# A change to a kernel

A Trainium2 kernel in Tile for eight cores. Each change is traced through the code before it is run; then its result is given, and at the end why.

## The inputs

From the reference program:

~~~python
kernel_name = 'mk_seq_preln_d1_jaxref_r4_123956'
~~~

The reference program's inputs, by name, type and shape, before any split over the cores:

~~~text
L0_attn_hidden_states: bfloat16 [2, 2048, 256]
L0_attn_Wq: bfloat16 [256, 256]
L0_attn_bq: bfloat16 [256]
L0_attn_Wqa: bfloat16 [256, 16]
L0_attn_bqa: bfloat16 [16]
L0_attn_Wk: bfloat16 [256, 256]
L0_attn_bk: bfloat16 [256]
L0_attn_Wka: bfloat16 [256, 16]
L0_attn_bka: bfloat16 [16]
L0_attn_Wt: bfloat16 [256, 256]
L0_attn_bt: bfloat16 [256]
L0_ffn_norm_weight: bfloat16 [256]
L0_ffn_router_w: bfloat16 [8, 256]
L0_ffn_sw1: bfloat16 [256, 1024]
L0_ffn_sb1: bfloat16 [1024]
L0_ffn_sw2: bfloat16 [1024, 256]
L0_ffn_sb2: bfloat16 [256]
L0_ffn_ew1: bfloat16 [8, 256, 1024]
L0_ffn_eb1: bfloat16 [8, 1024]
L0_ffn_ew2: bfloat16 [8, 1024, 256]
L0_ffn_eb2: bfloat16 [8, 256]
~~~

## The kernel

This version passes the check below.

~~~python
from contextlib import ExitStack
from concourse import mybir
from concourse.replica_groups import get_cc_xor_peer_info
import concourse.bass as bass
bf = mybir.dt.bfloat16
f32 = mybir.dt.float32
i16 = mybir.dt.int16
i32 = mybir.dt.int32
u32 = mybir.dt.uint32
ALU = mybir.AluOpType
ACT = mybir.ActivationFunctionType
AX = mybir.AxisListType
ENG = mybir.EngineType
def input_shard_spec():
    return {"L0_attn_hidden_states": ("core_a", ("core_b", "hbm"), None)}
def kernel(tc, ins, outs):
    nc = tc.nc
    out = outs[0]
    G = [list(range(8))]
    V, S, P, T = nc.vector, nc.scalar, nc.gpsimd, nc.tensor
    pid = V.partition_id()
    b4 = V.snap((pid // 4) * 4, min_val=0, max_val=4)
    x_in = ins["L0_attn_hidden_states"]
    def after(late, early):
        tc.add_manual_dep(late.ins, early.ins.name,
                          mybir.DependencyInfo(mybir.DependencyClass.Sync, mybir.DependencyReason.DATA), reason="pace")
    with ExitStack() as es:
        cp = es.enter_context(tc.sbuf_pool(name="const", bufs=1))
        wp = es.enter_context(tc.sbuf_pool(name="wts", bufs=1))
        sp = es.enter_context(tc.sbuf_pool(name="work", bufs=1))
        rp = es.enter_context(tc.sbuf_pool(name="rot", bufs=2))
        r4 = es.enter_context(tc.sbuf_pool(name="rot4", bufs=3))
        pacc = es.enter_context(tc.psum_pool(name="pacc", bufs=1))
        pmm = es.enter_context(tc.psum_pool(name="pmm", bufs=4))
        psm = es.enter_context(tc.psum_pool(name="psm", bufs=2))
        es.enter_context(tc.manual_schedule(engines={ENG.PE, ENG.SP, ENG.DVE, ENG.Activation, ENG.Pool}))
        def mm(shape, dt=f32):
            return pmm.tile(shape, dt, name="mm", tag="mm")
        def sm(shape, dt=f32):
            return psm.tile(shape, dt, name="sm", tag="sm")
        def wt(name, shape):
            return wp.tile(shape, bf, name=name)
        bj = cp.tile([128, 9], f32, name="bj")
        V.memset(bj[:], 0.0)
        V.tensor_copy(bj[:, 8:9], bj[:, bass.ds(b4, 1)])
        kd = "(k p) n -> p k n"
        xb = sp.tile([128, 4, 256], bf, name="xb")
        xsrc = x_in[0].rearrange("(p a) d -> p a d", a=4)
        Wq, Wk, Wt_ = wt("Wq", [128, 2, 256]), wt("Wk", [128, 2, 256]), wt("Wt", [128, 2, 256])
        Wqa, Wka = wt("Wqa", [128, 2, 16]), wt("Wka", [128, 2, 16])
        nc.sync.dma_start(out=xb[:, 0:2], in_=xsrc[:, 0:2])
        nc.scalar.dma_start(out=Wq[:], in_=ins["L0_attn_Wq"][:, :].rearrange(kd, p=128))
        nc.sync.dma_start(out=xb[:, 2:4], in_=xsrc[:, 2:4])
        nc.scalar.dma_start(out=Wqa[:], in_=ins["L0_attn_Wqa"][:, :].rearrange(kd, p=128))
        nc.sync.dma_start(out=Wk[:], in_=ins["L0_attn_Wk"][:, :].rearrange(kd, p=128))
        vecs = wt("vecs", [128, 4, 2])
        nc.sync.dma_start(out=Wka[:], in_=ins["L0_attn_Wka"][:, :].rearrange(kd, p=128))
        for i, n in enumerate(("L0_attn_bq", "L0_attn_bk", "L0_ffn_norm_weight", "L0_attn_bt")):
            nc.sync.dma_start(out=vecs[:, i], in_=ins[n][:].rearrange("(k p) -> p k", p=128))
        nc.sync.dma_start(out=Wt_[:], in_=ins["L0_attn_Wt"][:, :].rearrange(kd, p=128))
        rw, rows = wt("rw", [8, 256]), wt("rows", [1, 3, 256])
        nc.sync.dma_start(out=rw[:], in_=ins["L0_ffn_router_w"][:, :])
        for i, n in enumerate(("L0_attn_bq", "L0_attn_bt", "L0_ffn_sb2")):
            nc.sync.dma_start(out=rows[:, i], in_=ins[n][:].unsqueeze(0))
        sb1, eb1, eb2 = wt("sb1", [128, 8]), wt("eb1", [128, 8, 8]), wt("eb2", [8, 256])
        sw1, sw2 = wt("sw1", [128, 2, 1024]), wt("sw2", [128, 8, 256])
        w2r = "(p m) n -> p m n"
        ew1 = [wt(f"ew1_{e}", [128, 2, 1024]) for e in range(8)]
        ew2 = [wt(f"ew2_{e}", [128, 8, 256]) for e in range(8)]
        def load_big(t, src, gate):
            after(nc.sync.dma_start(out=t[:], in_=src), gate)
        def load_expert(e, which, gate):
            if which == 1:
                load_big(ew1[e], ins["L0_ffn_ew1"][e].rearrange(kd, p=128), gate)
            else:
                load_big(ew2[e], ins["L0_ffn_ew2"][e].rearrange(w2r, m=8), gate)
        onesb = cp.tile([128, 128], bf, name="onesb")
        P.memset(onesb[:], 1.0)
        identb = cp.tile([128, 128], bf, name="identb")
        P.affine_select(out=identb[:], in_=onesb[:], compare_op=ALU.is_equal, fill=0.0, base=0,
                        pattern=[[-1, 128]], channel_multiplier=1)
        cneg = cp.tile([128, 256], bf, name="cneg")
        P.memset(cneg[:], -1.0 / 256.0)
        Cm = cp.tile([128, 2, 256], bf, name="Cm")
        P.affine_select(out=Cm[:], in_=cneg[:].unsqueeze(1).to_broadcast([128, 2, 256]), compare_op=ALU.not_equal,
                        fill=255.0 / 256.0, base=0, pattern=[[128, 2], [-1, 256]], channel_multiplier=1)
        expo = cp.tile([128, 4], f32, name="expo")
        P.memset(expo[:], -0.5)
        onesf = cp.tile([128, 128], f32, name="onesf")
        P.memset(onesf[:], 1.0)
        warm = cp.tile([128, 1], f32, name="warm")
        S.activation(warm[:], onesb[:, 0:1], ACT.Exp)
        st = sp.tile([128, 4, 6], f32, name="st")
        mv = sp.tile([128, 4, 2], f32, name="mv")
        rs1 = sp.tile([128, 4], f32, name="rs1")
        xT = sp.tile([128, 2, 512], bf, name="xT")
        def tr_w(W):
            pt = mm([128, 2, 256], bf)
            for ki in range(2):
                for ko in range(2):
                    T.transpose(pt[:, ko, ki * 128:(ki + 1) * 128], W[:, ki, ko * 128:(ko + 1) * 128], identb[:])
            return pt
        def center(W, transposed):
            pt = mm([128, 2, 256])
            for j in range(2):
                for k in range(2):
                    if transposed:
                        T.matmul(pt[:, j], lhsT=W[:, k, j * 128:(j + 1) * 128], rhs=Cm[:, k], start=(k == 0), stop=(k == 1))
                    else:
                        T.matmul(pt[:, j], lhsT=Cm[:, k, j * 128:(j + 1) * 128], rhs=W[:, k], start=(k == 0), stop=(k == 1))
            return pt
        def wtile(name):
            return wp.tile([128, 2, 256], bf, name=name)
        def proj(Wc, a, pt):
            for k in range(2):
                T.matmul(pt[:], lhsT=xT[:, k, a * 128:(a + 1) * 128], rhs=Wc[:, k], start=(k == 0), stop=(k == 1))
        def stats(a):
            V.bn_stats(out=st[:, a], in_=xb[:, a])
            V.bn_aggr(out=mv[:, a], in_=st[:, a])
        def xT_half(h):
            pt = mm([128, 2, 256], bf)
            for a in range(2):
                for k in range(2):
                    T.transpose(pt[:, k, a * 128:(a + 1) * 128], xb[:, 2 * h + a, k * 128:(k + 1) * 128], identb[:])
            return pt
        def warm_pe(n):
            pt = mm([128, 128])
            for _ in range(n):
                T.matmul(pt[:], lhsT=onesb[:], rhs=onesb[:], start=True, stop=True)
        warm_pe(17)
        p0 = xT_half(0)
        S.copy(xT[:, :, 0:256], p0[:])
        pWqT = center(Wq, True)
        WqTc = wtile("WqTc")
        S.copy(WqTc[:], pWqT[:])
        p1 = xT_half(1)
        ve1 = sp.tile([128, 4], f32, name="ve1")
        def bn(a):
            V.bn_stats(out=st[:, a], in_=xb[:, a])
        def ag(a):
            V.bn_aggr(out=mv[:, a], in_=st[:, a])
        bn(0)
        bn(1)
        ag(0)
        bn(2)
        ag(1)
        bn(3)
        ag(2)
        ag(3)
        V.tensor_scalar(out=ve1[:], in0=mv[:, :, 1], scalar1=1e-5, scalar2=None, op0=ALU.add)
        P.tensor_tensor(out=rs1[:], in0=ve1[:], in1=expo[:], op=ALU.pow)
        V.tensor_copy(xT[:, :, 256:512], p1[:])
        hm0 = cp.tile([128, 2, 16], f32, name="hm0")
        hm = cp.tile([128, 2, 16], f32, name="hm")
        P.affine_select(out=hm0[:], in_=onesf[:, :32].rearrange("p (k h) -> p k h", k=2), compare_op=ALU.is_ge, fill=0.0, base=0,
                        pattern=[[128, 2], [-16, 16]], channel_multiplier=1)
        P.affine_select(out=hm[:], in_=hm0[:], compare_op=ALU.is_ge, fill=0.0, base=15,
                        pattern=[[-128, 2], [16, 16]], channel_multiplier=-1)
        warm_pe(3)
        pf = sm([128, 2, 16])
        for ki in range(2):
            for ko in range(2):
                T.matmul(pf[:, ki], lhsT=WqTc[:, ko, ki * 128:(ki + 1) * 128], rhs=Wqa[:, ko], start=(ko == 0), stop=(ko == 1))
        Wqq = sp.tile([128, 2, 16], bf, name="Wqq")
        V.tensor_scalar(out=Wqq[:], in0=pf[:], scalar1=0.25, scalar2=None, op0=ALU.mult)
        pWqc = center(Wq, False)
        Wqc = wtile("Wqc")
        S.copy(Wqc[:], pWqc[:])
        triu = cp.tile([128, 128], bf, name="triu")
        P.affine_select(out=triu[:], in_=onesb[:], compare_op=ALU.is_gt, fill=0.0, base=0,
                        pattern=[[1, 128]], channel_multiplier=-1)
        iot = cp.tile([128, 1024], i16, name="iot")
        P.iota(iot[:], pattern=[[1, 1024]], base=0, channel_multiplier=0)
        io8 = cp.tile([128, 8, 8], f32, name="io8")
        P.iota(io8[:], pattern=[[0, 8], [1, 8]], base=0, channel_multiplier=0, allow_small_or_imprecise_dtypes=True)
        def score_mm(LT, W):
            ps = sm([128, 4, 16])
            for a in range(4):
                for k in range(2):
                    T.matmul(ps[:, a], lhsT=LT[:, k, a * 128:(a + 1) * 128], rhs=W[:, k], start=(k == 0), stop=(k == 1))
            return ps
        def b4h(ap):
            return ap.unsqueeze(1).to_broadcast([128, 4, 16])
        def soft_max(ps, tag, fill1, fill2, fill3):
            sc = sp.tile([128, 4, 16], f32, name="sc" + tag)
            V.tensor_tensor(out=sc[:], in0=ps[:], in1=rs1[:].unsqueeze(2).to_broadcast([128, 4, 16]), op=ALU.mult)
            m16 = sp.tile([128, 16], bf, name="m16" + tag)
            V.tensor_reduce(out=m16[:], in_=sc[:].rearrange("p a h -> p h a"), axis=AX.X, op=ALU.max)
            pT = sm([16, 128], bf)
            T.transpose(pT[:], m16[:], identb[:])
            fill1()
            nm = sp.tile([16, 1], f32, name="nm" + tag)
            V.tensor_reduce(out=nm[:], in_=pT[:], axis=AX.X, op=ALU.max, negate=True)
            mb = sp.tile([16, 128], bf, name="mb" + tag)
            V.tensor_scalar(out=mb[:], in0=onesb[:16, :], scalar1=nm[:], scalar2=None, op0=ALU.mult)
            pa = sm([128, 2, 3, 16])
            T.matmul(pa[:, :, 2], lhsT=mb[:], rhs=identb[:16, :16].unsqueeze(1).to_broadcast([16, 2, 16]), start=True, stop=True)
            fill2()
            d = sp.tile([128, 4, 16], f32, name="d" + tag)
            V.tensor_tensor(out=d[:], in0=sc[:], in1=b4h(pa[:, 0, 2]), op=ALU.add)
            E = sp.tile([128, 4, 16], bf, name="E" + tag)
            S.activation(E[:], d[:], ACT.Exp)
            fill3()
            return E, pa
        def pool_send(E, pa, tok, tag):
            for j in range(2):
                for a in range(4):
                    T.matmul(pa[:, j, 0], lhsT=tok[:, a, j * 128:(j + 1) * 128], rhs=E[:, a], start=(a == 0), stop=(a == 3))
            for a in range(4):
                T.matmul(pa[:, :, 1], lhsT=onesb[:], rhs=E[:, a].unsqueeze(1).to_broadcast([128, 2, 16]), start=(a == 0), stop=(a == 3))
            t = sp.tile([128, 2, 3, 16], f32, name="t" + tag)
            V.tensor_tensor(out=t[:], in0=pa[:], in1=hm[:].unsqueeze(2).to_broadcast([128, 2, 3, 16]), op=ALU.mult)
            pay = sp.tile([128, 6], f32, name="pay" + tag)
            V.tensor_reduce(out=pay[:], in_=t[:].rearrange("p k j h -> p (k j) h"), axis=AX.X, op=ALU.add)
            al = sp.tile([128, 8, 6], f32, name="al" + tag)
            with tc.collective(replica_groups=G, shared_outs=[al[:]], sems=1) as cc:
                (recv,) = cc.sems
                inc = cc.remote_dma_broadcast_einops(al[:], pay[:], remote_sem=recv, repeat="R p f -> S p R f")
                cc.wait_inc(recv, inc, acquire=[al[:]])
            return al
        def combine(al, tag):
            my = al[:, bass.ds(b4, 4), :].rearrange("p r (k j) -> p r k j", k=2)
            M = sp.tile([128, 2], f32, name="M" + tag)
            first = V.tensor_reduce(out=M[:], in_=my[:, :, :, 2].rearrange("p r k -> p k r"), axis=AX.X, op=ALU.min)
            F = sp.tile([128, 4, 2], f32, name="F" + tag)
            V.tensor_tensor(out=F[:], in0=M[:].unsqueeze(1).to_broadcast([128, 4, 2]), in1=my[:, :, :, 2], op=ALU.subtract)
            F2 = sp.tile([128, 4, 2], f32, name="F2" + tag)
            S.activation(F2[:], F[:], ACT.Exp)
            W = sp.tile([128, 4, 2, 2], f32, name="W" + tag)
            V.tensor_tensor(out=W[:], in0=my[:, :, :, 0:2], in1=F2[:].unsqueeze(3).to_broadcast([128, 4, 2, 2]), op=ALU.mult)
            R = sp.tile([128, 2, 2], f32, name="R" + tag)
            V.tensor_reduce(out=R[:], in_=W[:].rearrange("p r k j -> p k j r"), axis=AX.X, op=ALU.add)
            pr = sp.tile([128, 2], f32, name="pr" + tag)
            ri = sp.tile([128, 2], f32, name="ri" + tag)
            V.reciprocal(ri[:], R[:, :, 1])
            V.tensor_tensor(out=pr[:], in0=R[:, :, 0], in1=ri[:], op=ALU.mult)
            return pr, first
        Qt = sp.tile([128, 4, 256], bf, name="Qt")
        Kt = sp.tile([128, 4, 256], bf, name="Kt")
        Wkc = wtile("Wkc")
        def evac_tok(eng, dst, a, pt):
            if eng is S:
                S.activation(dst[:, a], pt[:], ACT.Copy, scale=rs1[:, a:a + 1])
            else:
                V.tensor_scalar(out=dst[:, a], in0=pt[:], scalar1=rs1[:, a:a + 1], scalar2=None, op0=ALU.mult)
        ps = score_mm(xT, Wqq)
        def tok_tile(Wc, dst, a, eng):
            pt = mm([128, 256])
            proj(Wc, a, pt)
            return lambda: evac_tok(eng, dst, a, pt)
        def fills(Wc, dst):
            late = []
            def f1():
                tok_tile(Wc, dst, 0, S)()
            def f2():
                late.append(tok_tile(Wc, dst, 1, S))
                late.append(tok_tile(Wc, dst, 2, V))
                late.append(tok_tile(Wc, dst, 3, S))
            def f3():
                for f in late:
                    f()
            return f1, f2, f3
        Eq, paq = soft_max(ps, "q", *fills(Wqc, Qt))
        alq = pool_send(Eq, paq, Qt, "q")
        pWkc = center(Wk, False)
        S.copy(Wkc[:], pWkc[:])
        vecf = cp.tile([128, 4, 2], f32, name="vecf")
        V.tensor_copy(vecf[:], vecs[:])
        Wka25 = sp.tile([128, 2, 16], f32, name="Wka25")
        V.tensor_scalar(out=Wka25[:], in0=Wka[:], scalar1=0.25, scalar2=None, op0=ALU.mult)
        Wkab = sp.tile([128, 2, 16], f32, name="Wkab")
        V.tensor_tensor(out=Wkab[:], in0=Wka25[:], in1=vecf[:, 0].unsqueeze(2).to_broadcast([128, 2, 16]), op=ALU.mult)
        kT = sp.tile([128, 2, 512], bf, name="kT")
        for j in range(2):
            pt = mm([128, 512])
            for k in range(2):
                T.matmul(pt[:], lhsT=Wkc[:, k, j * 128:(j + 1) * 128], rhs=xT[:, k], start=(k == 0), stop=(k == 1))
            (S.copy if j == 0 else V.tensor_copy)(kT[:, j], pt[:])
        pr1, g1 = combine(alq, "q")
        after(nc.sync.dma_start(out=sb1[:], in_=ins["L0_ffn_sb1"][:].rearrange("(p m) -> p m", m=8)), g1)
        after(nc.sync.dma_start(out=eb2[:], in_=ins["L0_ffn_eb2"][:, :]), g1)
        load_big(sw1, ins["L0_ffn_sw1"][:, :].rearrange(kd, p=128), g1)
        load_big(sw2, ins["L0_ffn_sw2"][:, :].rearrange(w2r, m=8), g1)
        Wa = sp.tile([128, 2, 16], bf, name="Wa")
        for k in range(2):
            V.scalar_tensor_tensor(out=Wa[:, k], in0=Wka25[:, k], scalar=pr1[:, k:k + 1], in1=Wkab[:, k], op0=ALU.mult, op1=ALU.add)
        qT = sp.tile([128, 2, 512], bf, name="qT")
        for k in range(2):
            pt = mm([128, 512], bf)
            for a in range(4):
                T.transpose(pt[:, a * 128:(a + 1) * 128], Qt[:, a, k * 128:(k + 1) * 128], identb[:])
            S.activation(qT[:, k], pt[:], ACT.Identity, bias=vecf[:, 0, k:k + 1])
        warm_pe(8)
        ps = score_mm(kT, Wa)
        pq = sp.tile([128, 2], f32, name="pq")
        V.tensor_tensor(out=pq[:], in0=pr1[:], in1=vecf[:, 0], op=ALU.add)
        x1p = [pacc.tile([128, 2, 256], f32, name=f"x1p{h}") for h in range(2)]
        def x1(a):
            return x1p[a // 2][:, a % 2]
        def acc_mm(a, lhsT, rhs, start=False, stop=False):
            T.matmul(x1(a), lhsT=lhsT, rhs=rhs, start=start, stop=stop, skip_group_check=True)
        Ek, pak = soft_max(ps, "k", *fills(Wkc, Kt))
        alk = pool_send(Ek, pak, Kt, "k")
        sb1f = cp.tile([128, 8], f32, name="sb1f")
        P.tensor_copy(sb1f[:], sb1[:])
        eoS = []
        for i in range(2):
            t = sp.tile([128, 2, 512], bf, name=f"eoS{i}")
            P.memset(t[:], 0.0)
            eoS.append(t)
        ev = sp.tile([128, 4, 7, 256], bf, name="ev")
        P.memset(ev[:], 0.0)
        WqT, WtT = wtile("WqT"), wtile("WtT")
        p = tr_w(Wt_)
        S.copy(WtT[:], p[:])
        prw = sm([128, 2, 8], bf)
        for k in range(2):
            T.transpose(prw[:, k], rw[:, k * 128:(k + 1) * 128], identb[:8, :8])
        Rf = sp.tile([128, 2, 8], f32, name="Rf")
        V.tensor_tensor(out=Rf[:], in0=prw[:], in1=vecf[:, 2].unsqueeze(2).to_broadcast([128, 2, 8]), op=ALU.mult)
        def split(dst, src):
            V.tensor_copy(dst[:, :, 0:8], src)
            V.tensor_tensor(out=dst[:, :, 8:16], in0=src, in1=dst[:, :, 0:8], op=ALU.subtract)
        RH = sp.tile([128, 2, 16], bf, name="RH")
        split(RH, Rf[:])
        for a in range(4):
            acc_mm(a, identb[:], xb[:, a], start=(a % 2 == 0))
            acc_mm(a, identb[:], Qt[:, a])
            for i in range(2):
                acc_mm(a, onesb[0:1, :], rows[:, i])
        p = tr_w(Wq)
        def hl_mm(dst, l0, l1, W):
            for i, (k, o) in enumerate(((0, 0), (1, 0), (0, 8), (1, 8))):
                T.matmul(dst, lhsT=(l0, l1)[k], rhs=W[:, k, o:o + 8], start=(i == 0), stop=(i == 3))
        pwr = sm([128, 2, 8])
        for j in range(2):
            hl_mm(pwr[:, j], WtT[:, 0, j * 128:(j + 1) * 128], WtT[:, 1, j * 128:(j + 1) * 128], RH)
        warm_pe(8)
        def s48(name):
            return sp.tile([128, 4, 8], f32, name=name)
        def s4(name):
            return sp.tile([128, 4], f32, name=name)
        def bc(ap):
            return ap.unsqueeze(2).to_broadcast([128, 4, 8])
        def be(ap):
            return ap.unsqueeze(1).to_broadcast([128, 4, 8])
        pr2, g2 = combine(alk, "k")
        S.copy(WqT[:], p[:])
        load_expert(0, 1, g2)
        after(nc.sync.dma_start(out=eb1[:], in_=ins["L0_ffn_eb1"][:, :].rearrange("e (p m) -> p e m", m=8)), g2)
        load_expert(0, 2, g2)
        for e in range(1, 8):
            load_expert(e, 1, g2)
            load_expert(e, 2, g2)
        pk = sp.tile([128, 2], f32, name="pk")
        for k in range(2):
            V.tensor_scalar(out=pk[:, k:k + 1], in0=pr2[:, k:k + 1], scalar1=vecf[:, 1, k:k + 1], scalar2=pq[:, k:k + 1],
                            op0=ALU.add, op1=ALU.mult)
        Wts = sp.tile([128, 2, 256], bf, name="Wts")
        for k in range(2):
            V.tensor_scalar(out=Wts[:, k], in0=Wt_[:, k], scalar1=pk[:, k:k + 1], scalar2=None, op0=ALU.mult)
        WtR = sp.tile([128, 2, 8], f32, name="WtR")
        V.tensor_copy(WtR[:], pwr[:])
        bqb = sp.tile([128, 2, 128], bf, name="bqb")
        btb = sp.tile([128, 2, 128], bf, name="btb")
        for k in range(2):
            V.tensor_scalar(out=bqb[:, k], in0=onesb[:], scalar1=vecf[:, 0, k:k + 1], scalar2=None, op0=ALU.mult)
            V.tensor_scalar(out=btb[:, k], in0=onesb[:], scalar1=vecf[:, 3, k:k + 1], scalar2=None, op0=ALU.mult)
        RHm = sp.tile([128, 2, 8], f32, name="RHm")
        for k in range(2):
            V.scalar_tensor_tensor(out=RHm[:, k], in0=WtR[:, k], scalar=pk[:, k:k + 1], in1=Rf[:, k], op0=ALU.mult, op1=ALU.add)
        RM = sp.tile([128, 2, 16], bf, name="RM")
        def x1_tile(a):
            for k in range(2):
                acc_mm(a, qT[:, k, a * 128:(a + 1) * 128], Wts[:, k], stop=(k == 1))
        for a in range(4):
            x1_tile(a)
        st2 = sp.tile([128, 4, 6], f32, name="st2")
        mv2 = sp.tile([128, 4, 2], f32, name="mv2")
        fr, nb2, ve2 = s4("fr"), s4("nb2"), s4("ve2")
        hh = sp.tile([128, 4, 256], bf, name="hh")
        nT = sp.tile([128, 2, 512], bf, name="nT")
        def bn2(a):
            V.bn_stats(out=st2[:, a], in_=x1(a))
        def ag2(a):
            V.bn_aggr(out=mv2[:, a], in_=st2[:, a])
        def pow2(h):
            hs = slice(2 * h, 2 * h + 2)
            V.tensor_scalar(out=ve2[:, hs], in0=mv2[:, hs, 1], scalar1=1.0 + 1e-8, scalar2=1e-13, op0=ALU.mult, op1=ALU.add)
            P.tensor_tensor(out=fr[:, hs], in0=ve2[:, hs], in1=expo[:, hs], op=ALU.pow)
        def ln2_apply(h):
            hs = slice(2 * h, 2 * h + 2)
            V.scalar_tensor_tensor(out=nb2[:, hs], in0=mv2[:, hs, 0], scalar=-1.0, in1=fr[:, hs], op0=ALU.mult, op1=ALU.mult)
            a = 2 * h
            V.tensor_scalar(out=hh[:, a], in0=x1(a), scalar1=mv2[:, a, 0:1], scalar2=fr[:, a:a + 1],
                            op0=ALU.subtract, op1=ALU.mult)
            a = 2 * h + 1
            S.activation(hh[:, a], x1(a), ACT.Identity, scale=fr[:, a:a + 1], bias=nb2[:, a:a + 1])
            pt = mm([128, 2, 256], bf)
            for a in range(2):
                for k in range(2):
                    T.transpose(pt[:, k, a * 128:(a + 1) * 128], hh[:, 2 * h + a, k * 128:(k + 1) * 128], identb[:])
            return pt
        def ln2_evac(h, pt):
            V.tensor_scalar(out=nT[:, 0, h * 256:(h + 1) * 256], in0=pt[:, 0], scalar1=vecf[:, 2, 0:1], scalar2=None, op0=ALU.mult)
            S.activation(nT[:, 1, h * 256:(h + 1) * 256], pt[:, 1], ACT.Copy, scale=vecf[:, 2, 1:2])
        bn2(0)
        bn2(1)
        ag2(0)
        ag2(1)
        split(RM, RHm[:])
        pow2(0)
        bn2(2)
        bn2(3)
        ag2(2)
        ag2(3)
        pow2(1)
        pb = sm([128, 6, 8])
        for a in range(4):
            sl = slice(a * 128, (a + 1) * 128)
            hl_mm(pb[:, a], xT[:, 0, sl], xT[:, 1, sl], RH)
        hl_mm(pb[:, 4], onesb[:], onesb[:], RH)
        hl_mm(pb[:, 5], btb[:, 0], btb[:, 1], RH)
        pg_ = sm([128, 3, 8])
        for j in range(2):
            hl_mm(pg_[:, j], WqT[:, 0, j * 128:(j + 1) * 128], WqT[:, 1, j * 128:(j + 1) * 128], RM)
        hl_mm(pg_[:, 2], bqb[:, 0], bqb[:, 1], RM)
        GM = sp.tile([128, 2, 16], bf, name="GM")
        csb = sp.tile([128, 2, 8], f32, name="csb")
        base = s48("base")
        pt0 = ln2_apply(0)
        split(GM, pg_[:, 0:2])
        V.tensor_copy(csb[:], pb[:, 4:6])
        V.tensor_tensor(out=base[:], in0=pb[:, 0:4], in1=be(csb[:, 1]), op=ALU.add)
        V.tensor_tensor(out=base[:], in0=base[:], in1=be(pg_[:, 2]), op=ALU.add)
        pt1 = ln2_apply(1)
        ln2_evac(0, pt0)
        pl = sm([128, 5, 8])
        hl_mm(pl[:, 4], onesb[:], onesb[:], GM)
        for a in range(4):
            sl = slice(a * 128, (a + 1) * 128)
            hl_mm(pl[:, a], xT[:, 0, sl], xT[:, 1, sl], GM)
        ln2_evac(1, pt1)
        lg, lgm, lm2, cg = s48("lg"), s48("lgm"), s48("lm2"), sp.tile([128, 8], f32, name="cg")
        V.tensor_copy(cg[:], pl[:, 4])
        V.tensor_tensor(out=lm2[:], in0=be(csb[:, 0]), in1=bc(mv2[:, :, 0]), op=ALU.mult)
        V.tensor_tensor(out=lgm[:], in0=be(cg[:]), in1=bc(mv[:, :, 0]), op=ALU.mult)
        V.tensor_tensor(out=lm2[:], in0=base[:], in1=lm2[:], op=ALU.subtract)
        V.tensor_tensor(out=lg[:], in0=pl[:, 0:4], in1=lgm[:], op=ALU.subtract)
        V.tensor_tensor(out=lg[:], in0=lg[:], in1=bc(rs1[:]), op=ALU.mult)
        V.tensor_tensor(out=lg[:], in0=lg[:], in1=lm2[:], op=ALU.add)
        V.tensor_tensor(out=lg[:], in0=lg[:], in1=bc(fr[:]), op=ALU.mult)
        gsh = rp.tile([128, 8, 512], bf, name="gsh", tag="g")
        def shared1(m, eng):
            ph = mm([128, 512])
            for k in range(2):
                T.matmul(ph[:], lhsT=sw1[:, k, m::8], rhs=nT[:, k], start=(k == 0), stop=(k == 1))
            if eng is S:
                S.activation(gsh[:, m], ph[:], ACT.Relu, bias=sb1f[:, m:m + 1])
            else:
                V.tensor_scalar(out=gsh[:, m], in0=ph[:], scalar1=sb1f[:, m:m + 1], scalar2=0.0, op0=ALU.add, op1=ALU.max)
        def shared2(a):
            for m in range(8):
                acc_mm(a, gsh[:, m, a * 128:(a + 1) * 128], sw2[:, m])
            acc_mm(a, onesb[0:1, :], rows[:, 2])
        for m in range(3):
            shared1(m, S)
        ex, pr = s48("ex"), s48("pr")
        S.activation(ex[:], lg[:], ACT.Exp, scale=-1.0)
        V.tensor_scalar(out=ex[:], in0=ex[:], scalar1=1.0, scalar2=None, op0=ALU.add)
        V.reciprocal(pr[:], ex[:])
        mx8 = s48("mx8")
        ix8 = sp.tile([128, 4, 8], u32, name="ix8")
        for a in range(4):
            V.max(out=mx8[:, a], in_=pr[:, a])
        for a in range(4):
            V.max_index(out=ix8[:, a], in_max=mx8[:, a], in_values=pr[:, a])
        ixf = sp.tile([128, 4, 2], f32, name="ixf")
        V.tensor_copy(ixf[:], ix8[:, :, 0:2])
        oh = sp.tile([128, 4, 2, 8], f32, name="oh")
        V.tensor_tensor(out=oh[:], in0=io8[:].rearrange("p (a t) e -> p a t e", a=4),
                        in1=ixf[:].unsqueeze(3).to_broadcast([128, 4, 2, 8]), op=ALU.is_equal)
        mask = sp.tile([128, 4, 8], bf, name="mask")
        V.tensor_tensor(out=mask[:], in0=oh[:, :, 0], in1=oh[:, :, 1], op=ALU.add)
        for m in range(3, 8):
            shared1(m, S)
        pe2 = sm([128, 2, 8], bf)
        for k in range(2):
            T.transpose(pe2[:, k], eb2[:, k * 128:(k + 1) * 128], identb[:8, :8])
        eb2T = sp.tile([128, 2, 8], f32, name="eb2T")
        prk = sm([128, 5, 8])
        for a in range(4):
            T.matmul(prk[:, 4], lhsT=onesb[:], rhs=mask[:, a], start=(a == 0), stop=(a == 3))
        for a in range(4):
            for j in range(a + 1):
                T.matmul(prk[:, a], lhsT=(triu[:] if j == a else onesb[:]), rhs=mask[:, j], start=(j == 0), stop=(j == a))
        mb_, rk = s48("mb_"), s48("rk")
        V.tensor_scalar(out=mb_[:], in0=mask[:], scalar1=1024.0, scalar2=-1024.0, op0=ALU.mult, op1=ALU.add)
        ci = sp.tile([1, 8], i32, name="ci")
        V.tensor_scalar(out=ci[:], in0=prk[0:1, 4], scalar1=1.0, scalar2=512.0, op0=ALU.max, op1=ALU.min)
        V.tensor_tensor(out=rk[:], in0=prk[:, 0:4], in1=mb_[:], op=ALU.add)
        cnt = sp.tile([128, 8], f32, name="cnt")
        V.tensor_copy(cnt[:], prk[:, 4])
        rank = s48("rank")
        V.tensor_copy(rank[:], prk[:, 0:4])
        V.tensor_copy(eb2T[:], pe2[:])
        eb1f = cp.tile([128, 8, 8], f32, name="eb1f")
        P.tensor_copy(eb1f[:], eb1[:])
        shared2(0)
        inc_ = sp.tile([128, 8], f32, name="inc_")
        V.tensor_tensor_scan(out=inc_[:], data0=onesf[:, :8], data1=cnt[:], initial=0.0, op0=ALU.mult, op1=ALU.add)
        off = sp.tile([128, 8], f32, name="off")
        V.tensor_tensor(out=off[:], in0=inc_[:], in1=cnt[:], op=ALU.subtract)
        oi = sp.tile([1, 8], i32, name="oi")
        V.tensor_copy(oi[:], off[0:1, :])
        why = "counts are clamped to 1..512 and offsets are prefix sums of the 1024 picks"
        _, n_e = nc.values_load_multi_w_load_instructions(ci[0:1, :], engines=[ENG.PE, ENG.Activation, ENG.DVE], min_val=0, max_val=512,
                                                          skip_runtime_bounds_check_because=why)
        sh = {}
        for nm, eng in (("T", T), ("S", S), ("V", V)):
            sh[nm] = [eng.shape_register(e) for e in range(8)]
            for q in range(2):
                eng.move_shape(sh[nm][4 * q:4 * q + 4], [[(1, n_e[e])] for e in range(4 * q, 4 * q + 4)])
        def dyn(nm, e, ap):
            return ap.shape_from_register(sh[nm][e])
        xga = {}
        Pes = {}
        def build(e):
            Pe = rp.tile([128, 4, 512], bf, name="Pe")
            for a in range(4):
                V.tensor_scalar(out=dyn("V", e, Pe[:, a]), in0=dyn("V", e, iot[:, 0:512]), scalar1=rk[:, a, e:e + 1], scalar2=None, op0=ALU.is_equal)
            Pes[e] = Pe
        def gather(e):
            xga[e] = r4.tile([128, 2, 512], bf, name="xga")
            for k in range(2):
                pg = mm([128, 512])
                for a in range(4):
                    T.matmul(dyn("T", e, pg[:]), lhsT=hh[:, a, k * 128:(k + 1) * 128], rhs=dyn("T", e, Pes[e][:, a]), start=(a == 0), stop=(a == 3))
                S.activation(dyn("S", e, xga[e][:, k]), dyn("S", e, pg[:]), ACT.Copy, scale=vecf[:, 2, k:k + 1])
        build(0)
        shared2(1)
        gather(0)
        build(1)
        shared2(2)
        gather(1)
        shared2(3)
        _, o_e = nc.values_load_multi_w_load_instructions(oi[0:1, :], engines=[ENG.DVE], min_val=0, max_val=1024,
                                                          skip_runtime_bounds_check_because=why)
        V.tensor_tensor(out=rank[:], in0=rank[:], in1=be(off[:]), op=ALU.add)
        pos, wgt = [], []
        den = s4("den")
        V.tensor_tensor(out=den[:], in0=mx8[:, :, 0], in1=mx8[:, :, 1], op=ALU.add)
        V.tensor_scalar(out=den[:], in0=den[:], scalar1=1e-6, scalar2=None, op0=ALU.add)
        V.reciprocal(den[:], den[:])
        for i in range(2):
            t = s48(f"gp{i}")
            V.tensor_tensor(out=t[:], in0=rank[:], in1=oh[:, :, i], op=ALU.mult)
            p_ = s4(f"pos{i}")
            V.tensor_reduce(out=p_[:], in_=t[:], axis=AX.X, op=ALU.add)
            w_ = s4(f"w{i}")
            V.tensor_tensor(out=w_[:], in0=mx8[:, :, i], in1=den[:], op=ALU.mult)
            pos.append(p_)
            wgt.append(w_)
        Pw = sp.tile([128, 4, 1024], bf, name="Pw")
        Sm = sp.tile([128, 8, 512], bf, name="Sm")
        def onehots(a):
            t1 = r4.tile([128, 1024], bf, name="t1")
            t2 = r4.tile([128, 1024], bf, name="t2")
            V.tensor_scalar(out=t1[:], in0=iot[:], scalar1=pos[0][:, a:a + 1], scalar2=wgt[0][:, a:a + 1], op0=ALU.is_equal, op1=ALU.mult)
            V.tensor_scalar(out=t2[:], in0=iot[:], scalar1=pos[1][:, a:a + 1], scalar2=wgt[1][:, a:a + 1], op0=ALU.is_equal, op1=ALU.mult)
            P.tensor_tensor(out=Pw[:, a], in0=t1[:], in1=t2[:], op=ALU.add)
        def sm_block(j, copy):
            pt = mm([128, 512], bf)
            for a in range(4):
                T.transpose(pt[:, a * 128:(a + 1) * 128], Pw[:, a, j * 128:(j + 1) * 128], identb[:])
            copy(Sm[:, j], pt[:])
        eoT = sp.tile([128, 2, 1536], bf, name="eoT")
        gs = {}
        def stage1(e):
            g = rp.tile([128, 8, 512], bf, name="g")
            for m in range(8):
                ph = mm([128, 512])
                for k in range(2):
                    T.matmul(dyn("T", e, ph[:]), lhsT=ew1[e][:, k, m::8], rhs=dyn("T", e, xga[e][:, k]), start=(k == 0), stop=(k == 1))
                if m % 2 == 0:
                    S.activation(dyn("S", e, g[:, m]), dyn("S", e, ph[:]), ACT.Relu, bias=eb1f[:, e, m:m + 1])
                else:
                    V.tensor_scalar(out=dyn("V", e, g[:, m]), in0=dyn("V", e, ph[:]), scalar1=eb1f[:, e, m:m + 1], scalar2=0.0, op0=ALU.add, op1=ALU.max)
            gs[e] = g
        def stage2(e):
            for k in range(2):
                po = sm([128, 512])
                for m in range(8):
                    T.matmul(dyn("T", e, po[:]), lhsT=ew2[e][:, m, k * 128:(k + 1) * 128], rhs=dyn("T", e, gs[e][:, m]), start=(m == 0), stop=(m == 7))
                S.activation(dyn("S", e, eoS[e % 2][:, k]), dyn("S", e, po[:]), ACT.Identity, bias=eb2T[:, k, e:e + 1])
            V.tensor_copy(eoT[:, :, bass.ds(o_e[e], 512)], eoS[e % 2][:])
        build(2)
        for a in range(4):
            onehots(a)
        for e in range(8):
            stage1(e)
            if e + 2 < 8:
                gather(e + 2)
            if e + 3 < 8:
                build(e + 3)
            if e:
                stage2(e - 1)
            for j in {4: (0, 1), 5: (2, 3), 6: (4, 5), 7: (6, 7)}.get(e, ()):
                sm_block(j, V.tensor_copy if j % 2 else S.copy)
        stage2(7)
        eo = sp.tile([128, 8, 256], bf, name="eo", tag="f4")
        for j in range(8):
            pt = mm([128, 256], bf)
            for k in range(2):
                T.transpose(pt[:, k * 128:(k + 1) * 128], eoT[:, k, j * 128:(j + 1) * 128], identb[:])
            (V.tensor_copy if j % 2 else S.copy)(eo[:, j], pt[:])
        of = out[:].flatten_outer_dims().rearrange("(r p a) d -> p r a d", r=8, p=128)
        order = (0, 2, 1, 3)
        obs = {}
        for a in order:
            for j in range(8):
                acc_mm(a, Sm[:, j, a * 128:(a + 1) * 128], eo[:, j], stop=(j == 7))
            ob = sp.tile([128, 256], bf, name=f"ob{a}")
            (V.tensor_copy if a % 2 else S.copy)(ob[:], x1(a))
            obs[a] = ob
        with tc.collective(replica_groups=G, shared_outs=[ev[:]], sems=4) as cc:
            for arm in tc.SwitchCoreId([ENG.Pool]):
                r = arm.logical % 8
                node, first = arm.node_id_4, arm.logical % 128 - r
                if r == 0:
                    cc.wait_entry_barrier(synchronizes=[ev[:]])
                    n = sum(get_cc_xor_peer_info(first + q, q, node_id_4=node).peer_dma_mask.bit_count() for q in range(1, 8))
                    for a in order:
                        cc.wait_inc(cc.sems[a], n, acquire=[ev[:, a]])
                else:
                    to = get_cc_xor_peer_info(first + r, r, node_id_4=node)
                    for a in order:
                        cc.remote_dma(ev[:, a, r - 1], obs[a][:], remote_sem=cc.sems[a], pid=to.peer_pid,
                                      routing_id=to.peer_routing_id, dma_engine_mask=to.peer_dma_mask)
        for a in order:
            nc.sync.dma_start(out=of[:, 0, a], in_=obs[a][:])
            nc.sync.dma_start(out=of[:, 1:8, a], in_=ev[:, a])
~~~

## The check

Each version is built for the chip and then run in the instruction-level simulator with its race detector on. The run must end, and the outputs must be finite and agree with the reference within bounds. A version can fail by a data race, a semaphore race, a deadlock, NaN or inf, wrong values, a read of memory that it has not written, or a refusal by the build. The simulator fills memory that was never written with NaN and refuses most reads of bytes that still belong to an earlier tile. Tile gives a tile its slot at its first write; tiles of one tag take their slots in the order in which the code first writes them, while other ready work may be reordered; a deadlock over slots is found when the kernel is built. The race detector takes semaphore waits and drains, with what follows from them, as order. Queue order serves between TensorE's matmuls and transposes, except in the row-tile case below; on another engine it does not order a compute instruction's write after an earlier compute instruction's read, whatever the distance. It also counts as data races, when nothing orders them, two engines on one PSUM bank and 32-partition quadrant, reads included; two matmuls from different row tiles of one tiling mode into one bank and quadrant; and two Pool instructions in which different Q7 cores both read or both write the same 16 partitions, the cores being counted from each operand's start partition. A wait on an engine's compute instruction covers its earlier compute instructions. Most reads of SBUF or PSUM bytes last written under another tensor's name are refused, padding included.

## Change 1, to the kernel above

~~~diff
--- before.py
+++ after.py
@@ -58,17 +58,21 @@
         for i, n in enumerate(("L0_attn_bq", "L0_attn_bk", "L0_ffn_norm_weight", "L0_attn_bt")):
             nc.sync.dma_start(out=vecs[:, i], in_=ins[n][:].rearrange("(k p) -> p k", p=128))
         nc.sync.dma_start(out=Wt_[:], in_=ins["L0_attn_Wt"][:, :].rearrange(kd, p=128))
-        rw, rows = wt("rw", [8, 256]), wt("rows", [1, 3, 256])
+        rw, rows, sb2r = wt("rw", [8, 256]), wt("rows", [2, 256]), wt("sb2r", [1, 256])
         nc.sync.dma_start(out=rw[:], in_=ins["L0_ffn_router_w"][:, :])
-        for i, n in enumerate(("L0_attn_bq", "L0_attn_bt", "L0_ffn_sb2")):
-            nc.sync.dma_start(out=rows[:, i], in_=ins[n][:].unsqueeze(0))
+        for i, n in enumerate(("L0_attn_bq", "L0_attn_bt")):
+            nc.sync.dma_start(out=rows[i:i + 1, :], in_=ins[n][:].unsqueeze(0))
+        nc.sync.dma_start(out=sb2r[:], in_=ins["L0_ffn_sb2"][:].unsqueeze(0))
         sb1, eb1, eb2 = wt("sb1", [128, 8]), wt("eb1", [128, 8, 8]), wt("eb2", [8, 256])
         sw1, sw2 = wt("sw1", [128, 2, 1024]), wt("sw2", [128, 8, 256])
         w2r = "(p m) n -> p m n"
-        ew1 = [wt(f"ew1_{e}", [128, 2, 1024]) for e in range(8)]
-        ew2 = [wt(f"ew2_{e}", [128, 8, 256]) for e in range(8)]
+        early = wp.tile([128, 4, 2048], bf, name="ew_early", tag="ew_early")
+        ew1 = [early[:, 2 * e].rearrange("p (k n) -> p k n", k=2) for e in range(2)]
+        ew2 = [early[:, 2 * e + 1].rearrange("p (m n) -> p m n", m=8) for e in range(2)]
+        ew1 += [wt(f"ew1_{e}", [128, 2, 1024])[:] for e in range(2, 8)]
+        ew2 += [wt(f"ew2_{e}", [128, 8, 256])[:] for e in range(2, 8)]
         def load_big(t, src, gate):
-            after(nc.sync.dma_start(out=t[:], in_=src), gate)
+            after(nc.sync.dma_start(out=t, in_=src), gate)
         def load_expert(e, which, gate):
             if which == 1:
                 load_big(ew1[e], ins["L0_ffn_ew1"][e].rearrange(kd, p=128), gate)
@@ -218,7 +222,7 @@
                 inc = cc.remote_dma_broadcast_einops(al[:], pay[:], remote_sem=recv, repeat="R p f -> S p R f")
                 cc.wait_inc(recv, inc, acquire=[al[:]])
             return al
-        def combine(al, tag):
+        def combine(al, tag, scale=None):
             my = al[:, bass.ds(b4, 4), :].rearrange("p r (k j) -> p r k j", k=2)
             M = sp.tile([128, 2], f32, name="M" + tag)
             first = V.tensor_reduce(out=M[:], in_=my[:, :, :, 2].rearrange("p r k -> p k r"), axis=AX.X, op=ALU.min)
@@ -233,7 +237,13 @@
             pr = sp.tile([128, 2], f32, name="pr" + tag)
             ri = sp.tile([128, 2], f32, name="ri" + tag)
             V.reciprocal(ri[:], R[:, :, 1])
-            V.tensor_tensor(out=pr[:], in0=R[:, :, 0], in1=ri[:], op=ALU.mult)
+            num = R[:, :, 0]
+            if scale is not None:
+                u = sp.tile([128, 2], f32, name="u" + tag)
+                V.tensor_tensor(out=u[:], in0=num, in1=scale[:], op=ALU.mult)
+                num = u[:]
+            pr = sp.tile([128, 2], f32, name="pr" + tag)
+            V.tensor_tensor(out=pr[:], in0=num, in1=ri[:], op=ALU.mult)
             return pr, first
         Qt = sp.tile([128, 4, 256], bf, name="Qt")
         Kt = sp.tile([128, 4, 256], bf, name="Kt")
@@ -244,26 +254,24 @@
             else:
                 V.tensor_scalar(out=dst[:, a], in0=pt[:], scalar1=rs1[:, a:a + 1], scalar2=None, op0=ALU.mult)
         ps = score_mm(xT, Wqq)
+        pWkc = center(Wk, False)
+        S.copy(Wkc[:], pWkc[:])
         def tok_tile(Wc, dst, a, eng):
             pt = mm([128, 256])
             proj(Wc, a, pt)
             return lambda: evac_tok(eng, dst, a, pt)
-        def fills(Wc, dst):
-            late = []
-            def f1():
-                tok_tile(Wc, dst, 0, S)()
-            def f2():
-                late.append(tok_tile(Wc, dst, 1, S))
-                late.append(tok_tile(Wc, dst, 2, V))
-                late.append(tok_tile(Wc, dst, 3, S))
-            def f3():
-                for f in late:
-                    f()
-            return f1, f2, f3
-        Eq, paq = soft_max(ps, "q", *fills(Wqc, Qt))
+        late = []
+        def fq1():
+            tok_tile(Wqc, Qt, 0, S)()
+        def fq2():
+            late.append(tok_tile(Wqc, Qt, 1, S))
+            late.append(tok_tile(Wqc, Qt, 2, V))
+            late.append(tok_tile(Wqc, Qt, 3, S))
+        def fq3():
+            for f in late:
+                f()
+        Eq, paq = soft_max(ps, "q", fq1, fq2, fq3)
         alq = pool_send(Eq, paq, Qt, "q")
-        pWkc = center(Wk, False)
-        S.copy(Wkc[:], pWkc[:])
         vecf = cp.tile([128, 4, 2], f32, name="vecf")
         V.tensor_copy(vecf[:], vecs[:])
         Wka25 = sp.tile([128, 2, 16], f32, name="Wka25")
@@ -275,31 +283,44 @@
             pt = mm([128, 512])
             for k in range(2):
                 T.matmul(pt[:], lhsT=Wkc[:, k, j * 128:(j + 1) * 128], rhs=xT[:, k], start=(k == 0), stop=(k == 1))
-            (S.copy if j == 0 else V.tensor_copy)(kT[:, j], pt[:])
+            S.copy(kT[:, j], pt[:])
         pr1, g1 = combine(alq, "q")
         after(nc.sync.dma_start(out=sb1[:], in_=ins["L0_ffn_sb1"][:].rearrange("(p m) -> p m", m=8)), g1)
         after(nc.sync.dma_start(out=eb2[:], in_=ins["L0_ffn_eb2"][:, :]), g1)
-        load_big(sw1, ins["L0_ffn_sw1"][:, :].rearrange(kd, p=128), g1)
-        load_big(sw2, ins["L0_ffn_sw2"][:, :].rearrange(w2r, m=8), g1)
+        load_big(sw1[:], ins["L0_ffn_sw1"][:, :].rearrange(kd, p=128), g1)
+        load_big(sw2[:], ins["L0_ffn_sw2"][:, :].rearrange(w2r, m=8), g1)
         Wa = sp.tile([128, 2, 16], bf, name="Wa")
         for k in range(2):
             V.scalar_tensor_tensor(out=Wa[:, k], in0=Wka25[:, k], scalar=pr1[:, k:k + 1], in1=Wkab[:, k], op0=ALU.mult, op1=ALU.add)
+        for a in range(4):
+            tok_tile(Wkc, Kt, a, S)()
         qT = sp.tile([128, 2, 512], bf, name="qT")
-        for k in range(2):
+        def q_transposed(k):
             pt = mm([128, 512], bf)
             for a in range(4):
                 T.transpose(pt[:, a * 128:(a + 1) * 128], Qt[:, a, k * 128:(k + 1) * 128], identb[:])
             S.activation(qT[:, k], pt[:], ACT.Identity, bias=vecf[:, 0, k:k + 1])
-        warm_pe(8)
+        q_transposed(0)
         ps = score_mm(kT, Wa)
         pq = sp.tile([128, 2], f32, name="pq")
         V.tensor_tensor(out=pq[:], in0=pr1[:], in1=vecf[:, 0], op=ALU.add)
+        bkq = sp.tile([128, 2], f32, name="bkq")
         x1p = [pacc.tile([128, 2, 256], f32, name=f"x1p{h}") for h in range(2)]
         def x1(a):
             return x1p[a // 2][:, a % 2]
         def acc_mm(a, lhsT, rhs, start=False, stop=False):
             T.matmul(x1(a), lhsT=lhsT, rhs=rhs, start=start, stop=stop, skip_group_check=True)
-        Ek, pak = soft_max(ps, "k", *fills(Wkc, Kt))
+        q_transposed(1)
+        def fk1():
+            for a in (0, 1):
+                acc_mm(a, identb[:], xb[:, a], start=(a % 2 == 0))
+        def fk2():
+            for a in (2, 3):
+                acc_mm(a, identb[:], xb[:, a], start=(a % 2 == 0))
+            acc_mm(0, identb[:], Qt[:, 0])
+        def fk3():
+            V.tensor_tensor(out=bkq[:], in0=pq[:], in1=vecf[:, 1], op=ALU.mult)
+        Ek, pak = soft_max(ps, "k", fk1, fk2, fk3)
         alk = pool_send(Ek, pak, Kt, "k")
         sb1f = cp.tile([128, 8], f32, name="sb1f")
         P.tensor_copy(sb1f[:], sb1[:])
@@ -308,8 +329,6 @@
             t = sp.tile([128, 2, 512], bf, name=f"eoS{i}")
             P.memset(t[:], 0.0)
             eoS.append(t)
-        ev = sp.tile([128, 4, 7, 256], bf, name="ev")
-        P.memset(ev[:], 0.0)
         WqT, WtT = wtile("WqT"), wtile("WtT")
         p = tr_w(Wt_)
         S.copy(WtT[:], p[:])
@@ -324,10 +343,9 @@
         RH = sp.tile([128, 2, 16], bf, name="RH")
         split(RH, Rf[:])
         for a in range(4):
-            acc_mm(a, identb[:], xb[:, a], start=(a % 2 == 0))
-            acc_mm(a, identb[:], Qt[:, a])
-            for i in range(2):
-                acc_mm(a, onesb[0:1, :], rows[:, i])
+            if a:
+                acc_mm(a, identb[:], Qt[:, a])
+            acc_mm(a, onesb[0:2, :], rows[:])
         p = tr_w(Wq)
         def hl_mm(dst, l0, l1, W):
             for i, (k, o) in enumerate(((0, 0), (1, 0), (0, 8), (1, 8))):
@@ -344,7 +362,7 @@
             return ap.unsqueeze(2).to_broadcast([128, 4, 8])
         def be(ap):
             return ap.unsqueeze(1).to_broadcast([128, 4, 8])
-        pr2, g2 = combine(alk, "k")
+        pr2, g2 = combine(alk, "k", pq)
         S.copy(WqT[:], p[:])
         load_expert(0, 1, g2)
         after(nc.sync.dma_start(out=eb1[:], in_=ins["L0_ffn_eb1"][:, :].rearrange("e (p m) -> p e m", m=8)), g2)
@@ -353,9 +371,7 @@
             load_expert(e, 1, g2)
             load_expert(e, 2, g2)
         pk = sp.tile([128, 2], f32, name="pk")
-        for k in range(2):
-            V.tensor_scalar(out=pk[:, k:k + 1], in0=pr2[:, k:k + 1], scalar1=vecf[:, 1, k:k + 1], scalar2=pq[:, k:k + 1],
-                            op0=ALU.add, op1=ALU.mult)
+        V.tensor_tensor(out=pk[:], in0=pr2[:], in1=bkq[:], op=ALU.add)
         Wts = sp.tile([128, 2, 256], bf, name="Wts")
         for k in range(2):
             V.tensor_scalar(out=Wts[:, k], in0=Wt_[:, k], scalar1=pk[:, k:k + 1], scalar2=None, op0=ALU.mult)
@@ -408,12 +424,12 @@
         bn2(1)
         ag2(0)
         ag2(1)
-        split(RM, RHm[:])
+        bn2(2)
         pow2(0)
-        bn2(2)
         bn2(3)
         ag2(2)
         ag2(3)
+        split(RM, RHm[:])
         pow2(1)
         pb = sm([128, 6, 8])
         for a in range(4):
@@ -430,11 +446,11 @@
         base = s48("base")
         pt0 = ln2_apply(0)
         split(GM, pg_[:, 0:2])
+        pt1 = ln2_apply(1)
+        ln2_evac(0, pt0)
         V.tensor_copy(csb[:], pb[:, 4:6])
         V.tensor_tensor(out=base[:], in0=pb[:, 0:4], in1=be(csb[:, 1]), op=ALU.add)
         V.tensor_tensor(out=base[:], in0=base[:], in1=be(pg_[:, 2]), op=ALU.add)
-        pt1 = ln2_apply(1)
-        ln2_evac(0, pt0)
         pl = sm([128, 5, 8])
         hl_mm(pl[:, 4], onesb[:], onesb[:], GM)
         for a in range(4):
@@ -450,7 +466,7 @@
         V.tensor_tensor(out=lg[:], in0=lg[:], in1=bc(rs1[:]), op=ALU.mult)
         V.tensor_tensor(out=lg[:], in0=lg[:], in1=lm2[:], op=ALU.add)
         V.tensor_tensor(out=lg[:], in0=lg[:], in1=bc(fr[:]), op=ALU.mult)
-        gsh = rp.tile([128, 8, 512], bf, name="gsh", tag="g")
+        gsh = sp.tile([128, 8, 512], bf, name="gsh")
         def shared1(m, eng):
             ph = mm([128, 512])
             for k in range(2):
@@ -462,9 +478,8 @@
         def shared2(a):
             for m in range(8):
                 acc_mm(a, gsh[:, m, a * 128:(a + 1) * 128], sw2[:, m])
-            acc_mm(a, onesb[0:1, :], rows[:, 2])
-        for m in range(3):
-            shared1(m, S)
+            acc_mm(a, onesb[0:1, :], sb2r[:])
+        shared1(0, S)
         ex, pr = s48("ex"), s48("pr")
         S.activation(ex[:], lg[:], ACT.Exp, scale=-1.0)
         V.tensor_scalar(out=ex[:], in0=ex[:], scalar1=1.0, scalar2=None, op0=ALU.add)
@@ -482,7 +497,7 @@
                         in1=ixf[:].unsqueeze(3).to_broadcast([128, 4, 2, 8]), op=ALU.is_equal)
         mask = sp.tile([128, 4, 8], bf, name="mask")
         V.tensor_tensor(out=mask[:], in0=oh[:, :, 0], in1=oh[:, :, 1], op=ALU.add)
-        for m in range(3, 8):
+        for m in range(1, 8):
             shared1(m, S)
         pe2 = sm([128, 2, 8], bf)
         for k in range(2):
@@ -543,7 +558,6 @@
         build(1)
         shared2(2)
         gather(1)
-        shared2(3)
         _, o_e = nc.values_load_multi_w_load_instructions(oi[0:1, :], engines=[ENG.DVE], min_val=0, max_val=1024,
                                                           skip_runtime_bounds_check_because=why)
         V.tensor_tensor(out=rank[:], in0=rank[:], in1=be(off[:]), op=ALU.add)
@@ -593,21 +607,33 @@
                 for m in range(8):
                     T.matmul(dyn("T", e, po[:]), lhsT=ew2[e][:, m, k * 128:(k + 1) * 128], rhs=dyn("T", e, gs[e][:, m]), start=(m == 0), stop=(m == 7))
                 S.activation(dyn("S", e, eoS[e % 2][:, k]), dyn("S", e, po[:]), ACT.Identity, bias=eb2T[:, k, e:e + 1])
+        def pack(e):
             V.tensor_copy(eoT[:, :, bass.ds(o_e[e], 512)], eoS[e % 2][:])
         build(2)
-        for a in range(4):
-            onehots(a)
+        onehots(0)
+        onehots(1)
+        onehots(2)
         for e in range(8):
             stage1(e)
+            if e == 0:
+                onehots(3)
+            if e >= 2:
+                pack(e - 2)
             if e + 2 < 8:
                 gather(e + 2)
             if e + 3 < 8:
                 build(e + 3)
             if e:
                 stage2(e - 1)
-            for j in {4: (0, 1), 5: (2, 3), 6: (4, 5), 7: (6, 7)}.get(e, ()):
-                sm_block(j, V.tensor_copy if j % 2 else S.copy)
+            if e == 3:
+                ev = wp.tile([128, 4, 7, 256], bf, name="ev", tag="ew_early")
+                P.memset(ev[:], 0.0)
+            for j in {3: (0, 1), 4: (2, 3), 5: (4, 5), 6: (6, 7)}.get(e, ()):
+                sm_block(j, V.tensor_copy)
         stage2(7)
+        pack(6)
+        pack(7)
+        shared2(3)
         eo = sp.tile([128, 8, 256], bf, name="eo", tag="f4")
         for j in range(8):
             pt = mm([128, 256], bf)
~~~

### Trace

1. The hunks, in order.
 - a: `rows` becomes [2,256] and a new `sb2r` is [1,256].
 - b: `early` [128,4,2048] under tag `ew_early` carries experts 0 and 1. `load_big` now takes an AP.
 - c: `combine` gains `scale`, tile `u`, and a second `pr = sp.tile(...)`.
 - d: `center(Wk)` moves ahead of the q softmax, and `fills` becomes `fq1..fq3`.
 - e: `kT` is evacuated by ScalarE only, `Kt` tiles move ahead of the k score, `q_transposed` is split, and `bkq` and `fk1..fk3` are new.
 - f: the early `ev` is removed, the x1 seeds are reordered, and `pk` gets a new formula.
 - g: `split(RM)`, `bn2(2)` and the `csb`/`base` lines move.
 - h: `gsh` goes to pool `sp`. `shared1` is split 1+7, and `shared2(3)` moves to the end.
 - i: `pack` is deferred, `onehots(3)` is moved, `ev` is in tag `ew_early` at e==3, and `sm_block` is one trip earlier.

2. Hunk a. Two DMAs write `rows[0:1]` and `rows[1:2]`, and `acc_mm(a, onesb[0:2, :], rows[:])` contracts K=2 from partition 0 on both operands, giving bq+bt per row. The old code added the same two rows with two K=1 matmuls. Both use the row strip starting at partition 0. `sb2r` is written by its DMA before `shared2` reads it. This closes.

3. Hunk b, indices. `early[:, 2*e]` is 2048 elements, viewed as 2×1024. `early[:, 2*e+1]` is viewed as 8×256. For e=0,1 the rows are 0,1,2,3, which are disjoint. The list is then extended by e=2..7 as APs, so `ew1[5]` is expert 5. `ew1[e][:, k, m::8]` slices 128 of 1024 elements. Both `sw1[:]` and `sw2[:]` are now passed as APs, matching `out=t`. This closes.

4. Hunk c: does the second `pr` tile wait for the first for ever, since `sp` has bufs=1 and both have name "pr"+tag? The first handle is never written: the only write is `V.tensor_tensor(out=pr[:], in0=num, in1=ri[:], ...)`, after the rebinding. A tile takes its slot at its first write, so the first handle holds none and the second takes it. Repeated names already occur ("t1", "mm"). What the builder does with a tile that has no accessor is not shown, so a small doubt stays.
 Values: with `scale=pq`, pr2 = num·pq/den. `pk = pr2 + bkq`, with `bkq = pq*vecf[:, 1]`, gives (pooled+bk)·pq, the old formula. `u` is "uk" only, a fresh name. `bkq` is written in `fk3`, before `combine(alk, "k", pq)`.

5. Hunk d. mm tiles after the score: pWkc, q0, q1, q2, q3, with four slots. q3 takes pWkc's slot, freed by `S.copy(Wkc[:], pWkc[:])`, which stands ahead of all q evacuations on ScalarE and needs only the Wk DMA, `Cm` and TensorE. q1..q3 are evacuated in `fq3`, after the exponential. No later mm tile comes before `fq3`, so no cycle forms.

6. Hunk e. mm order: kT0, kT1, Kt0..Kt3, qT0, qT1; each is followed by its ScalarE evacuation. ScalarE meets F2 of `combine(alq)` before the Kt evacuations and waits for the broadcast. The broadcast depends on `pay`, which depends on earlier TensorE and VectorE work on every core, none of it behind Kt. TensorE may stall, but the wait ends. `vecf` is written before `q_transposed`. All of `Kt` is written before `pool_send(Ek, pak, Kt, "k")`.
 sm slots for k: ps, pT, pa. pT takes the slot of `paq`, last read by the q `t` product, already issued. No extra sm tile was added.

7. Do the x1 seeds lose data to the start flag? Each `x1p` is 2×256×4 = 2048 bytes, one bank. TensorE issues a=0 with start, a=1 without, then a=2 with start, a=3 without, then Qt0. Per the Trainium skill's page on PSUM, a first matmul clears the bits over its bank, and a later one without it overwrites where clear. So a=1 and a=3 overwrite, and every write after these seeds adds. Only a=0 and a=2 start, each before anything else in its bank. In the loop `if a:` adds Qt for 1..3, and a=0 already had its Qt in `fk2`. Each is added once.

8. Hunk g. `RM` is written before `hl_mm(pg_..., RM)`. `bn2(2)` reads `x1p1`, completed by `x1_tile(2)` and `x1_tile(3)` earlier in code. sm: pb and pg_ hold both slots and pl takes pb's. The readers of pb (`csb`, `base`) stand before pl in code, and VectorE reaches them after `ln2_apply(1)` and `ln2_evac(0, pt0)`, which need transposes that TensorE issues before pl. No cycle forms. `csb` and `base` are still written before `lm2`.

9. Hunk h. `gsh` has its own tile, so `shared2(3)` after `stage2(7)` reads unoverwritten bytes; with the old tag it would have held a `g` slot. Space per partition: +8192 for `gsh`, −14336 for `ev`, early equals the four tiles it replaces (4×4096), rows −512 net, small tiles tens of bytes. Total falls. `shared2(3)` still comes before the final Sm matmuls on a=3 and its copy to `obs`.

10. Hunk i, `eoS` reuse. Trip 1: stage2(0) writes eoS[0]. Trip 2: pack(0), then stage2(1) writes eoS[1]. Trip 3: pack(1), then stage2(2) writes eoS[0], already packed. Trip 7: pack(5), stage2(6). Afterwards stage2(7) writes eoS[1], packed at trip 7; then pack(6), pack(7). The packs still run in ascending e on VectorE, so each one's tail past its count is overwritten by the next, as needed. All precede the `eoT` transposes.

11. Does the new `ev` overlap live weights, or deadlock? Readers of `early` are stage1(0), stage1(1), stage2(0) at trip 1 and stage2(1) at trip 2. `ev` is first written at trip 3 by `P.memset(ev[:], 0.0)`, after all of them in code. GpSimd waits there for TensorE, while TensorE needs from GpSimd only `Pw`, whose last part `onehots(3)` is queued at trip 0. So `sm_block(0)` at trip 3 does not depend on the memset.
 Slot size is max(16384, 14336). The memset covers every byte of `ev`, so the output DMA on any core reads only bytes under that name.

12. Could a peer's `remote_dma` land in core 0's `ev` while it still holds weights? The collective is declared with `shared_outs=[ev[:]]` after the memset, and core 0 calls `wait_entry_barrier(synchronizes=[ev[:]])`. The declaration makes the ready side depend on `ev`'s previous access, the memset, which itself followed the weights' readers. How the ready signal is emitted is not printed, but the dependency object is the same tile, and its only earlier access is the memset.

13. Remaining loop order. Pe has two slots: build(e+3) follows gather(e+1), issued a trip earlier. `t1`/`t2` for a=3 reuse a=0's slots after GpSimd's add. `sm_block` covers j=0..7 over trips 3..6, all before `Sm` is read. g: stage1(e) follows stage2(e-2). No cycle.

14. No fault followed to a failure. The riskiest new access is the memset and remote writing of `ev` over `early`; it is closed by `if e == 3:` coming after stage2(1). The unwritten duplicate `pr` is the leftover doubt, closed by slot assignment at first write. The forecast is a pass.

Verdict before the run: it passes the check (chance of passing: 83 in 100).

### Result

The version passed the check.

## Why change 1 passed

A near version deadlocked:

~~~text
concourse.bass_interp.DeadlockException: Deadlock detected!
Tile g_1001 (needed by I-1005, InstActivation from kernel.py::599) is waiting for a slot of tag 'g' (without tag= or offset=, a tile's tag is its name) of pool 'rot' (bufs=2); all of that tag's slots are held by g_945, gsh_696.
Tile mm_1018 (needed by I-1019, InstMatmult from kernel.py::597) is waiting for a slot of tag 'mm' (without tag= or offset=, a tile's tag is its name) of pool 'pmm' (bufs=4); all of that tag's slots are held by mm_1002, mm_1006, mm_1010, mm_1014.
If the tiles on a line above must be live at the same time, raise bufs= for their tag or give some of them another tag.
[cut]
~~~

From that version to this one (the hunks that bear on the fault; 4 others are left out):

~~~diff
--- before.py
+++ after.py
@@ -466,5 +467,5 @@
         V.tensor_tensor(out=lg[:], in0=lg[:], in1=lm2[:], op=ALU.add)
         V.tensor_tensor(out=lg[:], in0=lg[:], in1=bc(fr[:]), op=ALU.mult)
-        gsh = rp.tile([128, 8, 512], bf, name="gsh", tag="g")
+        gsh = sp.tile([128, 8, 512], bf, name="gsh")
         def shared1(m, eng):
             ph = mm([128, 512])
~~~

The easiest break is `shared2(3)`, moved from before the expert loop to after `stage2(7)`. It reads `gsh`, so `gsh` must now stay live through all eight `stage1` calls.

The line that keeps this right is `gsh = sp.tile([128, 8, 512], bf, name="gsh")`. It leaves both slots of tag `g` in `rot` to the experts, so `stage1(e)` needs only the slot that `stage2(e-2)` released on the previous trip.

The near version kept `gsh = rp.tile(..., tag="g")`. Its message lists the holders as `g_945` and `gsh_696`, with `g_1001` waiting: `stage1(0)` took the second slot and `stage1(1)` found none. `g_945` is freed by `stage2(0)` and `gsh_696` by `shared2(3)`, and both come later in TensorE's order. The first evacuation, I-1005, cannot write, so the four `mm` tiles stay full and I-1019, needing `mm_1018`, waits behind them.

Before the change the same tag was safe because `shared2(3)` stood ahead of the loop and freed `gsh`. The deciding rule, slots held until their readers finish and `bufs=2`, comes from the message and the code. The near version does not build, so nothing of it reaches a chip.

The trace in hindsight. The forecast was right. Step 9 decided it: it notes that `gsh` "has its own tile" and that under the old tag "it would have held a `g` slot"; step 13 then runs the `g` rotation. Neither carries the old tag through to the deadlock, and step 14 ranks the `ev` memset over `early` as riskiest instead.

Recounted: `gsh` +8192 bytes, `ev` 14336, `early` four times 4096, rows −512, all as stated.

Step 4 left open how the builder treats the unwritten first `pr`, and step 12 rested on an unprinted ready signal. The pass settles the first, and the second as far as the simulator's check goes.

To carry over. When the last reader of a tile moves behind a loop, count the slots of that tile's tag over the loop's trips (here, with `bufs=2`, the first two) with the tile still held, and check whether each release stands behind the instruction that waits for it.
